# A change to a kernel

A Trainium2 kernel in raw Bass. Each change is traced through the code before it is run; then its result is given, and at the end why.

## The inputs

The reference program's inputs, by name, type and shape:

~~~text
L0_attn_x: float32 [4, 1024, 128]
L0_attn_Wq: float32 [128, 128]
L0_attn_Wk: float32 [128, 128]
L0_attn_Wv: float32 [128, 128]
L0_attn_Wf1: float32 [128, 8]
L0_attn_Wf2: float32 [8, 128]
L0_attn_Wg: float32 [128, 16]
L0_attn_Wo1: float32 [128, 8]
L0_attn_Wo2: float32 [8, 128]
L0_attn_ln_w: float32 [128]
L0_attn_Wout: float32 [128, 128]
L0_ffn_w_router: float32 [16, 128]
L0_ffn_gate_up_proj: float32 [16, 128, 512]
L0_ffn_down_proj: float32 [16, 256, 128]
L0_ffn_w_gate: float32 [256, 128]
L0_ffn_w_up: float32 [256, 128]
L0_ffn_w_down: float32 [128, 256]
~~~

## The kernel

This version passes the check below. Parts that the changes do not touch are left out, as marked.

~~~python
import numpy as np
import concourse.bass as bass
from concourse import mybir
from contextlib import ExitStack
F32 = mybir.dt.float32
I32 = mybir.dt.int32
U32 = mybir.dt.uint32
ALU = mybir.AluOpType
ACT = mybir.ActivationFunctionType
AX = mybir.AxisListType
B, N, D = 4, 1024, 128
H = 16
HD = D // H
C = 32
P = 128
NOUT = (N + 2) // 3
L2 = -(-NOUT // C)
L1 = (N - C * L2) // C
T1 = C * L1
SKIP = (N - NOUT) - T1
NT = L1 + L2
ROWS = 3 * L2
LN_EPS = 1e-5
NORM_EPS = 1e-12
E, F = 16, 256
COLS = P * HD
HALF = COLS // 2
assert T1 + C * L2 == N and SKIP >= 0
U = 2
# ... lines 30 to 37 left out
    def __init__(self, t, first, n, g0, base):
        self.t, self.first, self.n, self.g0, self.base = t, first, n, g0, base
OTHERS = Tokens("others", [j for j in range(ROWS) if j % 3], 2 * B * (N // 3))
MIXED = Tokens("mixed", [j for j in range(ROWS) if j % 3 == 0], B * NOUT)
def row_valid():
    tok = 3 * L2 * (np.arange(P)[:, None] % C) - 3 * SKIP + np.arange(ROWS)[None, :]
    return (tok >= 0) & (tok < N)
def tokens_of(t):
    tok = 3 * L2 * (np.arange(P)[:, None] % C) - 3 * SKIP + np.asarray(t.rows)[None, :]
    return np.where((tok >= 0) & (tok < N), N * (np.arange(P)[:, None] // C) + tok, 0)
def constants():
# ... lines 49 to 68 left out
    parts["prefer"] = np.tile(E - np.arange(E)[None, :], (P, 1))
    parts["steps128"] = np.tile(P * np.arange(OTHERS.n)[None, :], (P, 1))
    parts["tileno"] = np.tile(np.arange(OTHERS.tiles)[None, :], (P, 1))
# ... lines 72 to 76 left out
CONST, AT = constants()
FF, Y, K, PP, VV = range(5)
HEAD = AT["diag8"][1]
GROUPS = [(L1 - 1, L1)]
GROUPS += [(max(hi - 4, 0), hi) for hi in range(L1 - 1, 0, -4)]
GROUPS += [(max(hi - 4, L1), hi) for hi in range(NT, L1, -4)]
QGROUPS = [(4 * g, min(4 * g + 4, L2)) for g in range(-(-L2 // 4))]
OGROUPS = [(4 * g, 4 * g + 4) for g in range((L2 - 3) // 4)] + [(L2 - 3, L2 - 1), (L2 - 1, L2)]
NG, NQ, NO = len(GROUPS), len(QGROUPS), len(OGROUPS)
def tile_of(step):
    return L1 - 1 - step if step < L1 else L1 + NT - 1 - step
NEED = [next(i for i in range(NT) if tile_of(i) == hi - 1) for lo, hi in GROUPS]
EARLY = 3
NORMED = {i: EARLY + i for i in range(NG - EARLY)}
# ... lines 91 to 139 left out
FIRST = [("xT", 0, 0), ("K", 0, 2), ("low", 0, 7), ("xT", 1, 1), ("K", 1, 3), ("wfo", 0, 7), ("squares", 0, 6),
# ... lines 141 to 144 left out
    def put(kind, n, b):
        at[kind, n] = (b, count[b])
        count[b] += 1
# ... lines 148 to 153 left out
PORT, PORT_FIRST, PORT_ALL = ports()
def spread(ap, *shape):
    return ap.to_broadcast([P, *shape])
def build(nc, a, out, xs, ys, scr):
    ctx = ExitStack()
    with ctx:
        def sb(name, shape, dt=F32):
            return ctx.enter_context(nc.sbuf_tensor(name, shape, dt))
        def sem(name):
            return ctx.enter_context(nc.semaphore(name))
        V, S, G, T = nc.vector, nc.scalar, nc.gpsimd, nc.tensor
        normed = nc.dram_tensor("normed", (B, N, D), F32).ap()
        slots = nc.dram_tensor("slot_rows", ((MIXED.tiles + 1) * P, 2 * D + 1), F32).ap()
# ... lines 167 to 195 left out
        at += 2 * 4 * HD * (HD + 1)
        ch_o = early[:, 0:HD * C * 4].rearrange("p (i c v) -> p i c v", i=HD, c=C)
        PIECE = HALF // (HD * HD)
        ENDS = (0, C // 2, C - 4, C)
        PIECE_AT = max(i for i in range(NT) for kind, n in uses(i) if kind == "rk") + 2
# ... lines 201 to 203 left out
        xf = sb("xf", [P, ROWS, D])
        steps = sb("steps", [P, NT, 5, P])
        qT = sb("qT", [P, L2 * P])
        gateT = sb("gateT", [P, L2 * P])
        wqkv = sb("wqkv", [P, 3, D])
        wgs = sb("wgs", [P, H])
        wge = sb("wge", [P, D])
        wlow = sb("wlow", [P, 2, HD])
        wlowT = sb("wlowT", [HD, 2, P])
        wup = sb("wup", [HD, 2, D])
        wfo = sb("wfo", [P, 2, D])
        wout = sb("wout", [P, D])
        lnw = sb("lnw", [P, 1])
        state = sb("state", [P, 2, HALF])
        grown = sb("grown", [P, 3, 2, HALF])
        decayed, work = grown[:, 0], grown[:, 1:3].rearrange("p e h x -> p h e x")
        work_all = grown[:, 1:3].rearrange("p e h x -> p (e h x)")
        uv = sb("uv", [P, 2, 2, HALF])
        ucopy, vterm = uv[:, 0], uv[:, 1]
        mv = sb("mv", [P, NT, 2])
        rstd = sb("rstd", [P, NT])
        shift = sb("shift", [P, NT])
        rk = sb("rk", [P, NT * H])
        stats = gateT[:, 0:NT * 6].rearrange("p (s x) -> p s x", x=6)
        osq = early[:, 0:L2 * P]
        rstd2 = sb("rstd2", [P, L2])
        ps = [ctx.enter_context(nc.psum_tensor(f"ps{i}", [P, 2, HALF], F32)) for i in range(4)]
        bank = [ps[i // 2][:, i % 2, :] for i in range(8)]
        s_cst, s_cst2, s_xf, s_wa = sem("s_const"), sem("s_const_rest"), sem("s_xf"), sem("s_low_weights")
        s_wkv, s_wq = sem("s_key_value_weights"), sem("s_query_weights")
        s_x = [sem(f"s_x_part{k}") for k in range(4)]
        s_wl = sem("s_wout_lnw")
        s_zero, s_xfz = sem("s_zeros"), sem("s_xf_zeroed")
        s_st, s_mv, s_sd, s_rs, s_xn = sem("s_stats"), sem("s_mv"), sem("s_std"), sem("s_rstd"), sem("s_xn")
        s_lns, s_xna, s_xst, s_rows, s_rowz = (sem("s_ln_shift"), sem("s_xn_act"), sem("s_xn_stored"), sem("s_rows_in"),
                                               sem("s_rows_zeroed"))
        s_filled = [sem(f"s_filled{b}") for b in range(8)]
        s_taken = [sem(f"s_taken{b}") for b in range(8)]
        s_wge = sem("s_wge")
        s_sq, s_nm, s_rk, s_rke = sem("s_ksq"), sem("s_normmax"), sem("s_rk"), sem("s_rk_spread")
        s_gk, s_y, s_yk, s_p = sem("s_gk"), sem("s_y"), sem("s_yk"), sem("s_p")
        two = lambda n: [sem(f"{n}{h}") for h in (0, 1)]
        s_state, s_prod, s_red, s_term = two("s_state"), two("s_prod"), two("s_red"), two("s_term")
        s_add, s_dec, s_uc, s_bp, s_ba = two("s_add"), two("s_dec"), two("s_uc"), two("s_bp"), two("s_ba")
        s_usum, s_uterm = two("s_usum"), two("s_uterm")
        s_bc = sem("s_bcopy")
        s_min, s_bin = sem("s_matrices_in"), sem("s_sums_in")
        s_mout, s_bout, s_sout = sem("s_m_out"), sem("s_b_out"), sem("s_s_out")
        s_cm, s_cb, s_ca = sem("s_chain_mul"), sem("s_chain_sums"), sem("s_chain_state")
        s_chout = sem("s_chain_out")
        s_cp, s_co, s_ce = sem("s_chain_pieces"), sem("s_chain_copied"), sem("s_chain_end_copied")
        s_vd, s_q = two("s_vd"), two("s_q")
        s_o, s_og, s_centred, s_osq = sem("s_o"), sem("s_og"), sem("s_centred"), sem("s_osq")
        s_var, s_sd2, s_rs2, s_at, s_x1 = sem("s_var"), sem("s_std2"), sem("s_rstd2"), sem("s_at"), sem("s_x1")
        gu = steps[:].rearrange("p a b c -> p (a b c)")[:, 0:E * 2 * F]
        dw = steps[:].rearrange("p a b c -> p (a b c)")[:, E * 2 * F:E * 3 * F]
        wnat = sb("wnat", [P, 7, D])
        wT_all = sb("wT", [P, 6 * P + E])
        wT = wT_all[:, 0:6 * P].rearrange("p (k x) -> p k x", k=6)
        wT_rest, wrT = wT_all[:, 4 * P:], wT_all[:, 6 * P:]
        uv_all = uv[:].rearrange("p a b c -> p (a b c)")
        wnat_all = wnat[:].rearrange("p k d -> p (k d)")
        rooms = [early[:, L2 * P:]]
        def take(n, dt=F32):
            k = next(k for k, r in enumerate(rooms) if r.shape[1] >= n)
            piece, rooms[k] = rooms[k][:, 0:n], rooms[k][:, n:]
            return piece if dt == F32 else piece.bitcast(dt)
        fb = {}
        assert ch_end + OTHERS.n * D + HALF <= L2 * COLS
        late = [early[:, ch_end + j * D:ch_end + (j + 1) * D] for j in range(OTHERS.n)]
        for t in (MIXED, OTHERS):
            q = {}
            fb[t.name] = q
            if t is OTHERS:
                back_at = L2 * COLS - rooms[0].shape[1]
                q["back"] = take(t.n * D)
                rooms = [early[:, nm:2 * nm], early[:, 2 * nm + nb:2 * nm + 2 * nb]]
                q["rows"] = late
                q["shared"] = late
                held = (decayed.rearrange("p a b -> p (a b)"), vterm.rearrange("p a b -> p (a b)"),
                        state[:].rearrange("p a b -> p (a b)"))
                q["scaled"] = [r[:, k * D:(k + 1) * D] for r in held for k in range(2 * HALF // D)][0:t.n]
                q["lg"] = take(t.n * E)
            else:
                w = 2 * D + 1
                rows, sent = take(t.n * D), take(t.n * w)
                q["rows"] = q["shared"] = [rows[:, j * D:(j + 1) * D] for j in range(t.n)]
                q["sent"] = [sent[:, j * w:(j + 1) * w] for j in range(t.n)]
                q["scaled"] = [r[:, 0:D] for r in q["sent"]]
                q["token"] = sent.rearrange("p (n d) -> p n d", d=w)[:, :, D]
                q["base"] = sent.rearrange("p (n d) -> p n d", d=w)[:, :, D + 1:]
                q["lg"] = take(t.n * E)
            q["r_te"], q["oh"] = take(t.tiles * E), take(t.n * E)
            for name in ("r_tot", "r_inc", "r_a", "r_keep"):
                q[name] = take(t.n * E)
            for name in ("r_nt", "r_ti", "r_ts", "r_one"):
                q[name] = take(E)
            q["r_tf"] = take(t.tiles)
            q["score"] = sb("score_" + t.name, [P, t.n])[:]
# ... lines 303 to 310 left out
        def xT_route(g):
            lo, hi = OTHERS.groups[g]
            return wnat_all[:, 0:(hi - lo) * P]
# ... lines 314 to 316 left out
        def og_of(j):
            g = next(g for g, (lo, hi) in enumerate(OGROUPS) if j < hi)
            at = (j - OGROUPS[g][0]) * P
            return og[g][:, at:at + P]
        def xT_shared(t, g):
            lo, hi = t.groups[g]
            return work_all[:, 0:(hi - lo) * P] if t is OTHERS else work_all[:, lo * P:hi * P]
# ... lines 324 to 330 left out
        e_xT = left[:, 2 * U * D:2 * U * (P + D)].rearrange("p (b u d) -> p b u d", b=2, u=U)
        DEEP = 4
        e_row = steps[:].rearrange("p a b c -> p (a b c)")[:, L1 * 5 * P:L1 * 5 * P + DEEP * U * (2 * D + 1)
                                                           ].rearrange("p (b u d) -> p b u d", b=DEEP, u=U)
        e_to = sb("e_to", [P, MIXED.tiles // U, U], I32)
        e_y = sb("e_y", [P, 2, U, P])
        e_sg = rk[:].rearrange("p (u d) -> p u d", u=U)
        e_h, e_hT = sb("e_h", [P, U, F]), sb("e_hT", [P, U, F])
        xnT = [e_h[:].rearrange("p u f -> p (u f)"), e_hT[:].rearrange("p u f -> p (u f)")]
        yk_at = e_y[:].rearrange("p b u d -> p (b u d)")
        b_x, b_h = bank[6][:, 0:U * P], bank[7]
        def b_gu(run, b):
            return (bank[0], bank[1]) if b and run is not RUNS[1] else (bank[4], bank[5])
        def b_y(run, b):
            return bank[6][:, U * P:] if run is RUNS[1] else bank[2 + (b if run is RUNS[2] else 0)][:, 0:U * P]
        b_gate, b_up, b_tok = (bank[0], bank[2]), (bank[1], bank[3]), bank[7]
        def b_xT(t, g):
            return bank[3] if t is MIXED and g == 0 else bank[6]
        b_var = bank[0]
        NW = -(-L2 // 3)
        def b_out_of(b):
            lo, hi = 3 * b, min(3 * b + 3, L2)
            return lo, hi, bank[4 + b][:, 0:(hi - lo) * (D + E)].rearrange("p (s x) -> p s x", x=D + E)
        b_rank = {OTHERS.name: (bank[4], bank[5]), MIXED.name: (bank[4], bank[5])}
        s_wf = sem("s_ffn_weights")
        s_we = sem("s_expert_weights")
        s_xz = sem("s_slots_zeroed")
        s_fst, s_fmv, s_fsd, s_frs, s_fn = (sem("s_f_stats"), sem("s_f_mv"), sem("s_f_std"), sem("s_f_rstd"),
                                            sem("s_f_normed"))
        s_flc, s_lgs, s_wc, s_wx = sem("s_logits"), sem("s_logits_scaled"), sem("s_router_centred"), sem("s_wout_scaled")
        s_fsh, s_mxs = sem("s_f_shift"), sem("s_max_scaled")
        s_ft, s_fx, s_fgu = sem("s_f_transposed"), sem("s_f_xT"), sem("s_f_gate_up")
        s_fsg, s_fh, s_fy, s_fa = sem("s_f_silu"), sem("s_f_h"), sem("s_f_y"), sem("s_f_added")
        s_link = sem("s_route_link")
        s_oh, s_rank, s_mx, s_score = sem("s_onehot"), sem("s_rank"), sem("s_max"), sem("s_score")
        s_idx, s_te, s_sc, s_scat = sem("s_slots"), sem("s_tile_experts"), sem("s_scaled"), {t: sem("s_scattered_" + t) for t in fb}
        s_ei, s_et, s_ex, s_eg, s_es = (two("s_e_in"), sem("s_e_transposed"), sem("s_e_xT"), sem("s_e_gate_up"),
                                        sem("s_e_silu"))
        s_eh, s_eht, s_ehc, s_ey, s_eo, s_ew = (sem("s_e_h"), sem("s_e_h_transposed"), sem("s_e_hT"), sem("s_e_y"),
                                                sem("s_e_out"), two("s_e_written"))
        s_gat, s_fin, s_out = two("s_gathered"), sem("s_final"), sem("s_out")
        s_to, s_sent, s_none = sem("s_e_tokens"), two("s_e_sent"), sem("s_no_row")
        s_row = [sem(f"s_e_rows{b}") for b in range(DEEP)]
        SETS = (OTHERS, MIXED)
        AHEAD = 14
        VAR_HALF = OGROUPS[1][1]
        TB = {OTHERS.name: 0, MIXED.name: OTHERS.n}
        GA = {OTHERS.name: 0, MIXED.name: len(OTHERS.groups)}
        both = OTHERS.tiles // U
        BESIDE = 11
        RUNS = [Run(OTHERS, 0, BESIDE, 0, (0, 0)),
                Run(OTHERS, BESIDE, both - BESIDE, BESIDE, ((BESIDE + 1) // 2, BESIDE // 2)),
                Run(MIXED, 0, MIXED.tiles // U, both, ((BESIDE + 1) // 2 + both - BESIDE, BESIDE // 2))]
        block = ctx.enter_context(nc.Block())
        ORDER = [s for lo, hi in GROUPS for s in range(lo, hi)]
        LN_BATCH = [5, 21]
        def ln_batch(n):
            at = ORDER.index(GROUPS[n][0])
            return 1 + sum(at >= x for x in LN_BATCH)
        BEGIN, SHARED_EVERY, PAIRS_FROM, PAIR_EVERY = 3, 5, 33, 3
        NOG = len(OTHERS.groups)
        def wide_of(n):
            lo, hi = GROUPS[n]
            return (hi - lo) * P
        def tiles3(ap, n):
            return ap[:, 0:wide_of(n)].rearrange("p (s x) -> p s x", x=P)
        def taken(kind, n):
            b, k = PORT[kind, n]
            return s_taken[b], k + 1
        def slot(lo, hi, k):
            return steps[:, lo:hi, k, :]
        def cols(ap, lo, hi):
            return ap[:, lo * P:hi * P].rearrange("p (s x) -> p s x", x=P)
        def psum(b, lo, hi):
            return bank[b][:, 0:(hi - lo) * P].rearrange("p (s x) -> p s x", x=P)
        def rows_of(ap, t, lo, hi):
            if t is MIXED:
                return ap[:, 3 * lo:3 * hi - 2:3, :]
            return ap[:, 3 * lo // 2:3 * hi // 2, :].rearrange("p (r q) d -> p r q d", q=3)[:, :, 1:3, :]
        def tiles_of(ap, t):
            if t is MIXED:
                return ap.rearrange("p (r d) -> p r d", d=D)
            return ap.rearrange("p (r q d) -> p r q d", q=2, d=D)
        def over_pairs(run, pair):
            for k in range(run.n):
                pair(0, k, run.n - 1 - k)
        REGION = ((0, L1), (L1, L2))
        def per_col(tile, k, n, h, w):
            x = slice(h * P // 2, (h + 1) * P // 2) if w == HD else slice(0, P)
            ap = steps[:, slice(tile, tile + 1) if type(tile) is int else bass.ds(tile, 1), k:k + n, x].rearrange("p t e x -> p (t e) x")
            return ap.unsqueeze(3).to_broadcast([P, n, P * 4 // w, w])
        def wide(ap, w):
            return ap.rearrange("p (e x w) -> p e x w", e=1, w=w)
        def routed(t):
            return (xs[t.name].rearrange("(m p) d -> p m d", p=P), ys[t.name].rearrange("(m p) d -> p m d", p=P))
        def pairs_in_out(engine, run):
            x_in, y_out = routed(run.t)
            def load(i, k):
                if type(i) is not int or i + k >= 2:
# ... lines 430 to 445 left out
            def x_tokens(b, lo, hi):
                if lo < L1:
                    return a["x"][b, 0:T1, :].rearrange("(c s) d -> c s d", s=L1)[:, lo:hi, :]
                return a["x"][b, T1:, :].rearrange("(c s) d -> c s d", s=L2)[:, lo - L1:hi - L1, :]
# ... lines 450 to 496 left out
            def pairs_of(ap):
                return ap.rearrange("g (r q) d -> g r q d", q=3)[:, :, 1:3, :]
# ... lines 499 to 557 left out
            def load_one(i):
                sp.wait_ge(s_et, i + run.g0)
                sp.dma_start(e_in[:, 0], x_in[:, bass.ds((i + run.first) * U, U), :]).then_inc(s_ei[0], 16)
            def store_one(i):
                sp.wait_ge(s_eo, i + (run.g0 + 2))
                sp.dma_start(y_out[:, bass.ds((i + run.first) * U, U), :], e_y[:, 0]).then_inc(s_ew[0], 16)
# ... lines 564 to 606 left out
        def _(act):
# ... lines 608 to 614 left out
            def score(t):
                if t is MIXED:
                    act.wait_ge(s_mxs, 1)
                else:
                    act.wait_ge(s_mx, 1)
                S.activation(fb[t.name]["score"], mx_mixed[:] if t is MIXED else fb[t.name]["mx"], ACT.Sigmoid
                             ).then_inc(s_score, 1)
            def row_std(b):
                q = fb[MIXED.name]
                lo, hi, sums = b_out_of(b)
                act.wait_ge(s_fmv, hi)
                S.activation(q["rstd"][:, lo:hi], q["mv"][:, lo:hi, 1], ACT.Sqrt, bias=eps[:]).then_inc(s_fsd, 1)
            def mixed_rows(b):
                q = fb[MIXED.name]
                lo, hi, sums = b_out_of(b)
                act.wait_ge(s_fsh, b + 1)
                for j in range(lo, hi):
                    S.activation(q["rows"][j], xf[:, MIXED.rows[j]], ACT.Identity, scale=q["rstd"][:, j:j + 1],
                                 bias=shift_mixed[:, j:j + 1]).then_inc(s_fn, 1)
            def std(lo, hi):
                act.wait_ge(s_mv, hi)
                S.activation(rstd[:, lo:hi], mv[:, lo:hi, 1], ACT.Sqrt, bias=eps[:]).then_inc(s_sd, 1)
# ... lines 637 to 643 left out
            def evict(kind, n, dst, func=ACT.Copy, cols=HALF, rows=P):
                b, k = PORT[kind, n]
                act.wait_ge(s_filled[b], k + 1)
                src = bank[b][0:rows, 0:cols]
                S.activation(dst, src, func).then_inc(s_taken[b], 1)
            def evict_slot(kind, n, k, func):
                lo, hi = GROUPS[n]
                b, at = PORT[kind, n]
                act.wait_ge(s_filled[b], at + 1)
                S.activation(slot(lo, hi, k), tiles3(bank[b], n), func).then_inc(s_taken[b], 1)
            def k_square(n):
                lo, hi = GROUPS[n]
                act.wait_ge(*taken("K", n))
                S.activation(slot(lo, hi, PP), slot(lo, hi, K), ACT.Square).then_inc(s_sq, 1)
            def k_norm(n):
                lo, hi = GROUPS[n]
                evict("squares", n, rk[:, lo * H:hi * H], ACT.Sqrt, (hi - lo) * H)
# ... lines 661 to 766 left out
            def states_out(k):
                lo, hi = ENDS[k:k + 2]
                act.wait_ge(s_ca, C + 1 + hi)
                S.activation(ch_o[:, :, lo:hi, :], ch_s[:, lo:hi].rearrange("p c v i -> p i c v"), ACT.Copy).then_inc(s_co, 1)
            def shared_rows(t, g):
                lo, hi = t.groups[g]
                act.wait_ge(s_ft, GA[t.name] + g + 1)
                S.activation(xT_shared(t, g), b_xT(t, g)[:, 0:(hi - lo) * P], ACT.Copy).then_inc(s_fx, 1)
# ... lines 775 to 835 left out
            def copy_x(run, i, k, b):
                act.wait_ge(s_et, i + (k + run.g0 + 1))
                S.activation(e_xT[:, b], b_x.rearrange("p (u d) -> p u d", u=U), ACT.Copy).then_inc(s_ex, 1)
            def silu(run, i, k, u, b):
                act.wait_ge(s_eg, i * U + ((k + run.g0) * U + u + 1))
                if type(i) is not int or i + k + run.g0:
                    act.wait_ge(s_eh, i * U + ((k + run.g0 - 1) * U + u + 1))
                S.activation(e_sg[:, u], b_gu(run, b)[u][:, 0:F], ACT.Silu).then_inc(s_es, 1)
            def copy_h(run, i, k):
                act.wait_ge(s_eht, i + (k + run.g0 + 1))
                S.activation(e_hT[:], b_h.rearrange("p (u x) -> p u x", u=U), ACT.Copy).then_inc(s_ehc, 1)
            def copy_y(run, i, k, b, written):
                act.wait_ge(s_ey, i + (k + run.g0 + 1))
                act.wait_ge(s_ew[b], written)
                S.activation(e_y[:, b], b_y(run, b).rearrange("p (u d) -> p u d", u=U), ACT.Copy).then_inc(s_eo, 1)
# ... lines 851 to 870 left out
                for u in range(U):
                    silu(run, 0, 0, u, 0)
                if run is RUNS[0]:
                    piece(5)
                over_pairs(run, pair)
            act.sem_inc(s_eo, 1)
            shared(OTHERS)
            pairs(RUNS[0])
            run = RUNS[1]
            def v_term(i, h):
                act.wait_ge(s_red[h], i + NT)
                tile = i + L1
                for v in range(4):
                    ins = S.activation(vterm[:, h].rearrange("p (x v) -> p x v", v=4)[:, :, v],
                                       steps[:, bass.ds(tile, 1), VV, :].rearrange("p a x -> p (a x)"),
                                       ACT.Copy, scale=c["diag8"][:, 4 * h + v:4 * h + v + 1])
                ins.then_inc(s_vd[h], 1)
            def step(i, begins, ends, more=True):
                if ends:
                    for u in range(U):
                        silu(run, i, -1, u, 0)
                v_term(i, 1)
                if begins:
                    copy_x(run, i, 0, 0)
                if ends:
                    copy_h(run, i, -1)
                if more:
                    v_term(i + 1, 0)
                if ends:
                    copy_y(run, i, -1, 0, i * 16 + 16 * run.base[0])
            v_term(0, 0)
            step(0, True, False)
            for i in range(1, run.n):
                step(i, True, True)
            step(run.n, False, True)
            for i in range(run.n + 1, L2 - 1):
                step(i, False, False)
            step(L2 - 1, False, False, more=False)
            S.activation(rstd2[:, 0:1], eps[:], ACT.Sqrt)
            def squares_of(g):
                lo, hi = OGROUPS[g]
                act.wait_ge(s_centred, g + 1)
                S.activation(osq[:, lo * P:hi * P], bank[4 + g][:, 0:(hi - lo) * P], ACT.Square).then_inc(s_osq, 1)
            def token_std(part, lo, hi):
                act.wait_ge(s_var, part + 1)
                S.activation(rstd2[:, lo:hi], b_var[:, lo:hi], ACT.Sqrt, bias=eps[:]).then_inc(s_sd2, 1)
            squares_of(0)
            squares_of(1)
            token_std(0, 0, VAR_HALF)
            squares_of(2)
            squares_of(3)
            token_std(1, VAR_HALF, L2)
            row_std(0)
            mixed_rows(0)
            row_std(1)
            mixed_rows(1)
            shared_rows(MIXED, 0)
            row_std(2)
            mixed_rows(2)
            row_std(3)
            shared(MIXED)
            pairs(RUNS[2])
        def pool_tt(dst, src, tile, k, h, w):
            tile = tile if type(tile) is int else G.snap(tile)
            return G.tensor_tensor(wide(dst, w), wide(src, w), per_col(tile, k, 1, h, w), ALU.mult)
        @block.gpsimd
        def _(pool):
            G.memset(zeros[:], 0.0).then_inc(s_zero, 1)
            G.memset(eps[:], LN_EPS).then_inc(s_zero, 1)
            G.memset(xf[:], 0.0).then_inc(s_xfz, 1)
            G.memset(no_row[:, 0:D], 0.0).then_inc(s_none, 1)
            G.memset(no_row[:, D:], float(B * N)).then_inc(s_none, 1)
            pool.wait_ge(s_wa, 80)
            G.tensor_copy(wge[:].rearrange("p (h i) -> p h i", i=HD),
                          wgs[:].unsqueeze(2).to_broadcast([P, H, HD])).then_inc(s_wge, 1)
            def scatter_tile(t, j):
                q, m = fb[t.name], t is MIXED
                pool.wait_ge(s_sc, TB[t.name] + j + 1 + m)
                G.indirect_dma_start(slots if m else xs[t.name],
                                     bass.IndirectOffsetOnAxis(ap=q["idx"][:, j:j + 1].bitcast(U32), axis=0),
                                     q["sent" if m else "scaled"][j], None).then_inc(s_scat[t.name], 16)
            def gather(t, lo, hi, part):
                q = fb[t.name]
                for k in (0, 1):
                    pool.wait_ge(s_ew[k], 16 * (RUNS[2].base[k] + 1))
                for j in range(lo, hi):
                    pool.wait_ge(s_o, next(g + 1 for g, (_, end) in enumerate(OGROUPS) if back_at + (j + 1) * D <= end * COLS))
                    G.indirect_dma_start(q["back"][:, j * D:(j + 1) * D], None, ys[t.name],
                                         bass.IndirectOffsetOnAxis(ap=q["idx"][:, j:j + 1].bitcast(U32), axis=0)
                                         ).then_inc(s_gat[part], 16)
            def gate_keys(n):
                lo, hi = GROUPS[n]
                pool.wait_ge(*taken("rk", n))
                pool.wait_ge(*taken("G", n))
                G.tensor_tensor(slot(lo, hi, PP), slot(lo, hi, Y), slot(lo, hi, K), ALU.mult).then_inc(s_gk, 1)
            def y_of(n):
                lo, hi = GROUPS[n]
                pool.wait_ge(s_gk, n + 1)
                pool.wait_ge(*taken("F", n))
                G.tensor_tensor(slot(lo, hi, Y), slot(lo, hi, PP), slot(lo, hi, FF), ALU.mult).then_inc(s_y, 1)
            def y_keys(n):
                lo, hi = GROUPS[n]
# ... lines 973 to 976 left out
                G.tensor_tensor(tiles3(yk_at, n), slot(lo, hi, Y), slot(lo, hi, K), ALU.mult).then_inc(s_yk, 1)
            def p_of(n):
                lo, hi = GROUPS[n]
                pool.wait_ge(*taken("c", n))
                G.tensor_tensor(slot(lo, hi, PP), slot(lo, hi, PP), slot(lo, hi, Y), ALU.subtract).then_inc(s_p, 1)
            gate_keys(0)
            y_of(0)
            y_keys(0)
            gate_keys(1)
            p_of(0)
            y_of(1)
            y_keys(1)
            for h in (0, 1):
                pool.sem_inc(s_bp[h], 1)
            def v_times_u(h, step):
                if step in NEED:
                    pool.wait_ge(*taken("V", NEED.index(step)))
                pool.wait_ge(s_uc[h], step + 2)
                pool.wait_ge(s_ba[h], step + 1)
                pool_tt(vterm[:, h], ucopy[:, h], tile_of(step), VV, h, HD).then_inc(s_bp[h], 1)
            def add_u_term(h, step):
                pool.wait_ge(s_uterm[h], step + 1)
                G.tensor_tensor(decayed[:, h], decayed[:, h], work[:, h, 1], ALU.add).then_inc(s_add[h], 1)
            for i in range(1, NT + 1):
                coming = NEED.index(i + 2) if i + 2 in NEED[2:] else None
                add_u_term(1, i - 1)
                if coming is not None:
                    gate_keys(coming)
                if i in NEED[1:]:
                    p_of(NEED.index(i))
                add_u_term(0, i - 1)
                if coming is not None:
                    y_of(coming)
                for h in (1, 0):
                    v_times_u(h, i - 1)
                if coming is not None:
                    y_keys(coming)
                if i in (2, 3, 4):
                    G.memset(xa_all if i == 2 else early[:, late0 + (i - 3) * OTHERS.n * D // 2:
                                                         late0 + (i - 2) * OTHERS.n * D // 2], 0.0).then_inc(s_rowz, 1)
            first = NT + 2
            SCATTER_AT = [j + 2 if j < 4 else SHARED_EVERY * (j // 4) + j % 4 + 1 for j in range(OTHERS.n)]
            def starts_out(k):
                cols = slice(4 * ENDS[k], 4 * ENDS[k + 1])
                if k < 2:
                    pool.wait_ge(s_co, k + 1)
                else:
                    pool.wait_ge(s_ce, 1)
                G.dma_start(scr["s"].rearrange("(l i) x -> l i x", i=HD)[:, :, cols],
                            ch_o[:, :, ENDS[k]:ENDS[k + 1], :].rearrange("l i c v -> l i (c v)")).then_inc(s_sout, 16)
            def starts_in(lo, hi):
                cols = slice(4 * ENDS[lo], 4 * ENDS[hi])
                pool.wait_ge(s_sout, 16 * hi)
                pool.wait_ge(s_mout, 32)
                pool.wait_ge(s_scat[OTHERS.name], 16 * OTHERS.n)
                G.dma_start(state[:].rearrange("p v (b x) -> p (v b) x", b=B)[:, :, cols],
                            scr["s"].rearrange("(g q) x -> q g x", q=P)[:, :, cols]).then_inc(s_chout, 16)
            pool.wait_ge(s_xz, 48)
            pool.wait_ge(s_idx, 1)
            for m in range(1, 2 * C):
                r, i = (m - 1) // C, (m - 1) % C
                pool.wait_ge(s_bin, 32 * (r + 1))
                if m > 2:
                    pool.wait_ge(s_ca, m - 2 + (m - 3) // C + 1)
                G.tensor_copy(ch_pr[:, m % 2, :, :, HD], ch_b[r][:, :, i, :]).then_inc(s_cb, 1)
                if m in SCATTER_AT:
                    scatter_tile(OTHERS, SCATTER_AT.index(m))
                if m == C + ENDS[1] + 5:
                    starts_out(0)
                if m == C + ENDS[1] + 9:
                    starts_in(0, 1)
                if m == C + ENDS[2] + 2:
                    starts_out(1)
            starts_out(2)
            starts_in(1, 3)
            pool.wait_ge(s_scat[OTHERS.name], 16 * OTHERS.n)
            for h in (0, 1):
                pool.sem_inc(s_q[h], 1)
            for i in range(L2):
                tile = i + L1
                for h in (0, 1):
                    pool.wait_ge(s_state[h], i + (first + 1))
                    pool_tt(decayed[:, h], state[:, h], tile, FF, h, 4).then_inc(s_dec[h], 1)
                for h in (0, 1):
                    pool.wait_ge(s_state[h], i + (first + 2))
                    G.tensor_tensor(qs[:, i, h],
                                    state[:, h].rearrange("p (x v) -> p x v", v=4),
                                    qT[:, i * P:(i + 1) * P].unsqueeze(2).to_broadcast([P, P, 4]),
                                    ALU.mult).then_inc(s_q[h], 1)
            gather(OTHERS, 0, AHEAD, 0)
            q, run = fb[MIXED.name], RUNS[2]
            def tokens(k):
                b = k % DEEP
                pool.wait_ge(s_row[b], 16 * (k // DEEP + 1))
                G.tensor_copy(e_to[:, k], e_row[:, b, :, D]).then_inc(s_to, 1)
            pool.wait_ge(s_xz, 48)
            pool.wait_ge(s_idx, 2)
            for g, (lo, hi) in enumerate(MIXED.groups):
                pool.wait_ge(s_fa, GA[MIXED.name] + g + 1)
                for j in range(lo, hi):
                    scatter_tile(MIXED, j)
            gather(OTHERS, AHEAD, OTHERS.n, 1)
            tokens(0)
            tokens(1)
            for k in range(run.n):
                if k + 2 < run.n:
                    tokens(k + 2)
                pool.wait_ge(s_to, k + 1)
                pool.wait_ge(s_eo, k + run.g0 + 2)
                for u in range(U):
                    G.indirect_dma_start(out_rows, bass.IndirectOffsetOnAxis(ap=e_to[:, k, u:u + 1].bitcast(U32), axis=0),
                                         e_y[:, k % 2, u], None, bounds_check=B * N - 1, oob_is_err=False
                                         ).then_inc(s_sent[k % 2], 16)
        @block.vector
        def _(dve):
            chained = [0]
            def settle():
                dve.wait_ge(s_link, chained[0])
            def later(ins):
                chained[0] += 1
                ins.then_inc(s_link, 1)
            def link(ins):
                later(ins)
                settle()
            def row_stats(lo, hi):
                q = fb[MIXED.name]
                dve.wait_ge(s_x1, hi)
                for j in range(lo, hi):
                    V.bn_stats(q["stats"][:, j], xf[:, MIXED.rows[j]]).then_inc(s_fst, 1)
            def row_means(lo, hi):
                q = fb[MIXED.name]
                for j in range(lo, hi):
                    dve.wait_ge(s_fst, j + 1)
                    V.bn_aggr(q["mv"][:, j], q["stats"][:, j]).then_inc(s_fmv, 1)
# ... lines 1111 to 1118 left out
            def centre_router():
                dve.wait_ge(s_wf, 80)
                link(V.bn_stats(wr_stats[0:E, 0:6], wnat[0:E, 6]))
                link(V.bn_aggr(wr_stats[0:E, 6:8], wr_stats[0:E, 0:6]))
                V.tensor_scalar(wnat[0:E, 6], wnat[0:E, 6], wr_stats[0:E, 6:7], None, ALU.subtract).then_inc(s_wc, 1)
# ... lines 1124 to 1194 left out
            def te_of(q):
                return q["r_te"][0:1].rearrange("p (m e) -> p m e", e=E)
# ... lines 1197 to 1262 left out
            def gate(run, i, k, b):
                if type(i) is not int or i + k + run.g0:
                    dve.wait_ge(s_eht, i + (k + run.g0))
                for u in range(U):
                    dve.wait_ge(s_es, i * U + ((k + run.g0) * U + u + 1))
                    V.tensor_tensor(e_h[:, u], e_sg[:, u], b_gu(run, b)[u][:, F:], ALU.mult).then_inc(s_eh, 1)
# ... lines 1269 to 1274 left out
            def ln_scale(batch):
                lo, hi = ([0] + LN_BATCH + [NT])[batch:batch + 2]
                dve.wait_ge(s_sd, batch + 1)
                V.reciprocal(rstd[:, lo:hi], rstd[:, lo:hi]).then_inc(s_rs, 1)
                dve.wait_ge(s_rs, batch + 1)
            def ln_shift(batch):
                lo, hi = ([0] + LN_BATCH + [NT])[batch:batch + 2]
                V.scalar_tensor_tensor(shift[:, lo:hi], mv[:, lo:hi, 0], -1.0, rstd[:, lo:hi], ALU.mult, ALU.mult
                                       ).then_inc(s_lns, 1)
            def norm(n):
                for s in range(*GROUPS[n]):
                    at = ORDER.index(s)
                    V.tensor_scalar(xr[s], xr[s], mv[:, at, 0:1], rstd[:, at:at + 1], ALU.subtract,
                                    ALU.mult).then_inc(s_xn, 1)
# ... lines 1289 to 1295 left out
            def keys(n):
                lo, hi = GROUPS[n]
                b, k = PORT["rk", n]
                dve.wait_ge(s_filled[b], k + 1)
                V.tensor_tensor(slot(lo, hi, K), slot(lo, hi, K), tiles3(bank[b], n), ALU.mult).then_inc(s_taken[b], 1)
            def c_keys(n):
                lo, hi = GROUPS[n]
                b, k = PORT["c", n]
                dve.wait_ge(s_filled[b], k + 1)
                V.tensor_tensor(slot(lo, hi, PP), slot(lo, hi, PP), tiles3(bank[b], n), ALU.mult).then_inc(s_taken[b], 1)
# ... lines 1306 to 1320 left out
            ROUTE_FROM = 22
            assert NT - ROUTE_FROM == 10
            def begin(h):
                V.tensor_copy(bank[2 * h].rearrange("p (x w) -> p x w", w=HD),
                              c["diag8"].unsqueeze(1).to_broadcast([P, P // 2, HD])).then_inc(s_state[h], 1)
# ... lines 1326 to 1345 left out
            def products(h, tile, ready, w):
                dve.wait_ge(s_state[h], ready)
                st = state[:, h].unsqueeze(1).to_broadcast([P, 2, HALF]).rearrange("p e (x w) -> p e x w", w=w)
                V.tensor_tensor(work[:, h].rearrange("p e (x w) -> p e x w", w=w), st, per_col(tile, Y, 2, h, w),
                                ALU.mult).then_inc(s_prod[h], 1)
            def grow(h, tile, ready):
                dve.wait_ge(s_state[h], ready)
                st = bank[2 * h].unsqueeze(1).to_broadcast([P, 3, HALF]).rearrange("p e (x w) -> p e x w", w=HD)
                V.tensor_tensor(grown[:, :, h].rearrange("p e (x w) -> p e x w", w=HD), st, per_col(tile, FF, 3, h, HD),
                                ALU.mult).then_inc(s_prod[h], 1)
# ... lines 1356 to 1372 left out
            def y_term(h, i):
                dve.wait_ge(s_red[h], i + 1)
                V.tensor_tensor(wide(bank[2 * h], HD), wide(bank[2 * h], HD), per_col(tile_of(i), K, 1, h, HD),
                                ALU.mult).then_inc(s_term[h], 1)
            def next_state(h, i, dst):
                dve.wait_ge(s_term[h], i + 1)
                dve.wait_ge(s_add[h], i + 1)
                V.tensor_tensor(dst, bank[2 * h], decayed[:, h], ALU.add).then_inc(s_state[h], 1)
# ... lines 1381 to 1390 left out
            def step(h, i):
                if i in NEED:
                    dve.wait_ge(s_yk, NEED.index(i) + 1)
                grow(h, tile_of(i), i + 1 + (i >= L1))
# ... lines 1395 to 1400 left out
            for i in range(1, NT + 1):
                u_term(1, i - 1)
                y_term(1, i - 1)
                if i == 1:
                    c_keys(1)
                u_term(0, i - 1)
                move_on(1, i)
                y_term(0, i - 1)
                if i < NT:
                    step(1, i)
                move_on(0, i)
                if i < NT:
                    step(0, i)
                    front(i)
            dve.wait_ge(s_xf, 16 * 3 * B)
            for h in (0, 1):
                dve.wait_ge(s_state[h], NT + 2)
            def beside(m):
                if 0 <= m < SHARED_EVERY * NOG:
                    g, at = m // SHARED_EVERY, m % SHARED_EVERY
                    if at in (0, 1):
                        shared_h(OTHERS, g, at)
                    elif at == 3:
                        shared_add(OTHERS, g)
                elif (m - PAIRS_FROM) % PAIR_EVERY == 0 and 0 <= (m - PAIRS_FROM) // PAIR_EVERY < BESIDE:
                    k = (m - PAIRS_FROM) // PAIR_EVERY
                    gate(RUNS[0], 0, k, k % 2)
            V.memset(ch_s[:, 0], 0.0).then_inc(s_ca, 1)
            for h in (0, 1):
                dve.wait_ge(s_uc[h], NT + 1)
            for r, n in ((0, C), (1, C - 1)):
                if r:
                    dve.wait_ge(s_ca, C + 1)
                    V.tensor_copy(ch_s[:, 0], ch_s[:, C]).then_inc(s_ca, 1)
                for i in range(n):
                    m = r * C + i + 1
                    dve.wait_ge(s_cp, (m - 1) // PIECE + 1)
                    dve.wait_ge(s_ca, m + r)
                    V.tensor_tensor(ch_pr[:, m % 2, :, :, 0:HD],
                                    ch_t[(m - 1) // PIECE % 2][:, i % PIECE].unsqueeze(1).to_broadcast([P, 4, HD, HD]),
                                    ch_s[:, i].unsqueeze(2).to_broadcast([P, 4, HD, HD]), ALU.mult).then_inc(s_cm, 1)
                    dve.wait_ge(s_cm, m)
                    dve.wait_ge(s_cb, m)
                    V.tensor_reduce(ch_s[:, i + 1], ch_pr[:, m % 2], AX.X, ALU.add).then_inc(s_ca, 1)
                    beside(m - BEGIN)
            dve.wait_ge(s_ca, 2 * C + 1)
            V.tensor_copy(ch_o[:, :, ENDS[2]:, :], ch_s[:, ENDS[2]:C].rearrange("p c v i -> p i c v")).then_inc(s_ce, 1)
            for k in range((2 * C - 1 - BEGIN - PAIRS_FROM) // PAIR_EVERY + 1, BESIDE):
                gate(RUNS[0], 0, k, k % 2)
            dve.wait_ge(s_chout, 32)
            for h in (0, 1):
                dve.sem_inc(s_state[h], 1)
            r0 = NT + 3
            products(0, L1, r0, 4)
            products(1, L1, r0, 4)
            update(0, L1, NT + 1, 4)
            def gated(g):
                lo, hi = OGROUPS[g]
                dve.wait_ge(s_o, g + 1)
                V.tensor_tensor(cols(og[g], 0, hi - lo), psum(4 + g, lo, hi), cols(gateT, lo, hi), ALU.mult).then_inc(s_og, 1)
            def token_scales(part, lo, hi):
                dve.wait_ge(s_sd2, part + 1)
                V.reciprocal(rstd2[:, lo:hi], rstd2[:, lo:hi]).then_inc(s_rs2, 1)
                dve.wait_ge(s_rs2, part + 1)
            def step(i, ends, first_gated=False):
                products(0, i + L1, i + r0, 4)
                update(1, i + (L1 - 1), i + NT, 4, i)
                if ends:
                    gate(RUNS[1], i, -1, 0)
                products(1, i + L1, i + r0, 4)
                if first_gated:
                    gated(0)
                update(0, i + L1, i + (NT + 1), 4, i + 1)
            for i in range(1, RUNS[1].n + 1):
                step(i, True)
            i = L2 - 1
            for k in range(RUNS[1].n + 1, i):
                step(k, False, k == L2 - 2)
            products(0, i + L1, i + r0, 4)
            update(1, i + (L1 - 1), i + NT, 4, i)
            products(1, i + L1, i + r0, 4)
            gated(1)
            update(0, i + L1, i + (NT + 1), 4, i + 1)
            update(1, NT - 1, NT + L2, 4, L2)
            lg_mixed = fb[MIXED.name]["lg"]
            def added(lo, hi, sums, at):
                for j in range(lo, hi):
                    row = xf[:, MIXED.rows[j]]
                    V.scalar_tensor_tensor(row, sums[:, j - at, 0:D], rstd2[:, j:j + 1], row, ALU.mult, ALU.add
                                           ).then_inc(s_x1, 1)
            def rows_of_bank(b):
                lo, hi, sums = b_out_of(b)
                dve.wait_ge(s_at, b + 1)
                V.tensor_tensor(lg_mixed.rearrange("p (n e) -> p n e", e=E)[:, lo:hi], sums[:, :, D:],
                                rstd2[:, lo:hi].unsqueeze(2).to_broadcast([P, hi - lo, E]), ALU.mult).then_inc(s_lgs, 1)
                added(lo, lo + 1, sums, lo)
                if b:
                    row_scales(b - 1)
                added(lo + 1, hi, sums, lo)
                row_stats(lo, hi)
                row_means(lo, hi)
# ... lines 1502 to 1516 left out
            def others_out(lo, hi):
                V.tensor_tensor(rows_of(xf, OTHERS, lo, hi), rows_of(xf, OTHERS, lo, hi),
                                tiles_of(fb[OTHERS.name]["back"], OTHERS)[:, lo // 2:hi // 2], ALU.add).then_inc(s_fin, 1)
# ... lines 1520 to 1542 left out
        def _(pe):
            def port(kind, n):
                b, k = PORT[kind, n]
                if k:
                    pe.wait_ge(s_taken[b], k)
                return bank[b]
            def filled(kind, n, ins):
                ins.then_inc(s_filled[PORT[kind, n][0]], 1)
# ... lines 1551 to 1585 left out
            def head_sum(n):
                pe.wait_ge(s_yk, n + 1)
                filled("c", n, T.matmul(port("c", n)[:, 0:wide_of(n)], c["block"], yk_at[:, 0:wide_of(n)],
                                        start=True, stop=True))
# ... lines 1590 to 1605 left out
            def gates(g):
                lo, hi = QGROUPS[g]
                pe.wait_ge(*taken("xaT", g))
                filled("gate", g, T.matmul(port("gate", g)[:, 0:(hi - lo) * P], wfo[:, 1], gateT[:, lo * P:hi * P],
                                           start=True, stop=True))
# ... lines 1611 to 1627 left out
            def out_transpose(n):
                pe.wait_ge(s_wl, 32)
                filled("woT", n, T.transpose(port("woT", n)[:, 0:P], wout[:], c["ident"]))
            def out_router(n):
                pe.wait_ge(*taken("woT", n))
                filled("woR", n, T.matmul(port("woR", n)[:, 0:E], woutT, wrT, start=True, stop=True))
            def out_centred(n):
                pe.wait_ge(s_cst2, 16)
                pe.wait_ge(s_wx, 1)
                pe.wait_ge(*taken("woR", n))
                filled("woC", n, T.matmul(port("woC", n)[:, 0:D + E], c["centre"], wide_out[:], start=True, stop=True))
# ... lines 1639 to 1798 left out
            def next_experts(run, i, k):
                for u in range(U):
                    pe.reg_mov(now[u], then[u])
                pe.load(then, fb[run.t.name]["te"][0:1, bass.ds(i * 4 + (k + run.first) * 4, U)])
# ... lines 1803 to 1833 left out
                def loaded(i, k):
                    return i * 8 + 16 * (k // 2 + 1 + run.base[k % 2])
# ... lines 1836 to 1859 left out
            run = RUNS[1]
            def forward(i, h):
                pe.wait_ge(s_prod[h], i + (NT + 1))
                T.matmul(bank[2 * h + 1], c["block"], work[:, h, 1], start=True, stop=True)
                T.matmul(bank[2 * h], c["minus"], work[:, h, 0], start=True, stop=False)
                pe.wait_ge(s_vd[h], i + 1)
                T.matmul(bank[2 * h], c["block"], vterm[:, h], start=False, stop=True).then_inc(s_red[h], 1)
            def step(i, begins, ends):
                forward(i, 0)
                if begins:
                    pe.wait_ge(s_eo, i + run.g0)
                    x_transposes(run, i, 0, 0, i * 16 + 16 * (run.base[0] + 1))
                    next_experts(run, i, 0)
                forward(i, 1)
                if ends:
                    h_transposes(run, i, -1)
                if begins:
                    for u in range(U):
                        gate_up(run, i, 0, 0, u)
                if ends:
                    down(run, i, -1, now if begins else then)
            pe.wait_ge(s_eo, run.g0 + 1)
            step(0, True, False)
            for i in range(1, run.n):
                step(i, True, True)
            step(run.n, False, True)
            def output(g):
                lo, hi = OGROUPS[g]
                for h in (0, 1):
                    pe.wait_ge(s_q[h], hi + 1)
                for odd in (0, 1):
                    heads = c["pair"][:, (1 - odd) * H:(3 - odd) * H]
                    for m in range(HD // 2):
                        v = 2 * m + odd
                        ins = T.matmul(bank[4 + g][m * 2 * H:(m + 1) * 2 * H, 0:(hi - lo) * P], heads,
                                       qs[:, lo:hi, v // 4, :, v % 4], start=not odd, stop=bool(odd),
                                       tile_position=(0, m * 2 * H))
                ins.then_inc(s_o, 1)
            def centred(g):
                lo, hi = OGROUPS[g]
                pe.wait_ge(s_og, g + 1)
                T.matmul(bank[4 + g][:, 0:(hi - lo) * P], c["centre"], og[g], start=True, stop=True).then_inc(s_centred, 1)
            def out_of(b):
                lo, hi, sums = b_out_of(b)
                pe.wait_ge(s_osq, b + 1)
                pe.wait_ge(s_og, next(g + 1 for g, (_, end) in enumerate(OGROUPS) if hi <= end))
                for j in range(lo, hi):
                    ins = T.matmul(sums[:, j - lo], og_of(j), wide_out[:], start=True, stop=True)
                ins.then_inc(s_at, 1)
            def variances(lo, hi):
                for g, (first, end) in enumerate(OGROUPS):
                    if lo <= first < hi:
                        pe.wait_ge(s_osq, g + 1)
                        for s in range(first, end):
                            ins = T.matmul(b_var[:, s:s + 1], osq[:, s * P:(s + 1) * P], c["share"], start=True, stop=True)
                ins.then_inc(s_var, 1)
            assert run.n + 1 <= L2 - 2 and NO == NW == 4
            for i in range(run.n + 1, L2 - 2):
                for h in (0, 1):
                    forward(i, h)
            for i in (L2 - 2, L2 - 1):
                output(i - L2 + 2)
                for h in (0, 1):
                    forward(i, h)
            pe.wait_ge(s_eo, run.g0 + run.n + 1)
            pe.wait_ge(s_bc, 2)
            centred(0)
            centred(1)
            pe.wait_ge(*taken("woC", 0))
            out_of(0)
            pe.wait_ge(s_state[0], NT + 3 + L2)
            variances(0, VAR_HALF)
            output(2)
            output(3)
            out_of(1)
            centred(2)
            centred(3)
            variances(VAR_HALF, L2)
            out_of(2)
            out_of(3)
            shared(MIXED)
            pe.wait_ge(s_fa, GA[MIXED.name] + len(MIXED.groups))
            pe.wait_ge(s_idx, 2)
            pairs(RUNS[2])
_NAMES = {
    "L0_attn_x": "x", "L0_attn_Wq": "Wq", "L0_attn_Wk": "Wk", "L0_attn_Wv": "Wv", "L0_attn_Wf1": "Wf1",
    "L0_attn_Wf2": "Wf2", "L0_attn_Wg": "Wg", "L0_attn_Wo1": "Wo1", "L0_attn_Wo2": "Wo2",
    "L0_attn_ln_w": "ln_w", "L0_attn_Wout": "Wout", "L0_ffn_w_router": "w_router",
    "L0_ffn_gate_up_proj": "gate_up_proj", "L0_ffn_down_proj": "down_proj", "L0_ffn_w_gate": "w_gate",
    "L0_ffn_w_up": "w_up", "L0_ffn_w_down": "w_down",
}
def kernel(**inputs):
    import concourse.bacc as bacc
    from concourse.bass_utils import run_bass_kernel_spmd
    nc = bacc.Bacc("TRN2", target_bir_lowering=False, num_devices=1)
    arrays, aps = {}, {}
    for name, short in _NAMES.items():
        arrays[short] = np.ascontiguousarray(inputs[name])
    arrays["const"] = CONST
    for short, v in arrays.items():
        aps[short] = nc.dram_tensor(short, v.shape, F32, kind="ExternalInput").ap()
    out = nc.dram_tensor("out", (B, N, D), F32, kind="ExternalOutput").ap()
    xs = {t.name: nc.dram_tensor("xs_" + t.name, ((t.tiles + 1) * P, D), F32).ap() for t in (OTHERS, MIXED)}
    ys = {t.name: nc.dram_tensor("ys_" + t.name, ((t.tiles + 1) * P, D), F32).ap() for t in (OTHERS, MIXED)}
    scr = {"m": [nc.dram_tensor(f"chain_m{r}", (B * P, COLS // B), F32).ap() for r in (0, 1)],
           "b": [nc.dram_tensor(f"chain_b{r}", (B * P, COLS // B), F32).ap() for r in (0, 1)],
           "s": nc.dram_tensor("chain_s", (P * HD, C * 4), F32).ap()}
    build(nc, aps, out, xs, ys, scr)
    r = run_bass_kernel_spmd(nc, [arrays], core_ids=[0])
    return r.results[0]["out"]
~~~

## The check

Each version is built for the chip and then run in the instruction-level simulator with its race detector on. The run must end, and the outputs must be finite and agree with the reference within bounds. A version can fail by a data race, a semaphore race, a deadlock, NaN or inf, wrong values, a read of memory that it has not written, or a refusal by the build. The simulator fills memory that was never written with NaN and refuses most reads of bytes that still belong to an earlier tile.

## Change 1, to the kernel above

~~~diff
--- before.py
+++ after.py
@@ -250,7 +250,7 @@
         s_min, s_bin = sem("s_matrices_in"), sem("s_sums_in")
         s_mout, s_bout, s_sout = sem("s_m_out"), sem("s_b_out"), sem("s_s_out")
         s_cm, s_cb, s_ca = sem("s_chain_mul"), sem("s_chain_sums"), sem("s_chain_state")
-        s_chout = sem("s_chain_out")
+        s_chout, s_part = sem("s_chain_out"), [sem(f"s_s_out{k}") for k in range(3)]
         s_cp, s_co, s_ce = sem("s_chain_pieces"), sem("s_chain_copied"), sem("s_chain_end_copied")
         s_vd, s_q = two("s_vd"), two("s_q")
         s_o, s_og, s_centred, s_osq = sem("s_o"), sem("s_og"), sem("s_centred"), sem("s_osq")
@@ -377,7 +377,7 @@
         TB = {OTHERS.name: 0, MIXED.name: OTHERS.n}
         GA = {OTHERS.name: 0, MIXED.name: len(OTHERS.groups)}
         both = OTHERS.tiles // U
-        BESIDE = 11
+        BESIDE = 12
         RUNS = [Run(OTHERS, 0, BESIDE, 0, (0, 0)),
                 Run(OTHERS, BESIDE, both - BESIDE, BESIDE, ((BESIDE + 1) // 2, BESIDE // 2)),
                 Run(MIXED, 0, MIXED.tiles // U, both, ((BESIDE + 1) // 2 + both - BESIDE, BESIDE // 2))]
@@ -917,10 +917,10 @@
             squares_of(0)
             squares_of(1)
             token_std(0, 0, VAR_HALF)
+            row_std(0)
             squares_of(2)
             squares_of(3)
             token_std(1, VAR_HALF, L2)
-            row_std(0)
             mixed_rows(0)
             row_std(1)
             mixed_rows(1)
@@ -1023,10 +1023,11 @@
                 else:
                     pool.wait_ge(s_ce, 1)
                 G.dma_start(scr["s"].rearrange("(l i) x -> l i x", i=HD)[:, :, cols],
-                            ch_o[:, :, ENDS[k]:ENDS[k + 1], :].rearrange("l i c v -> l i (c v)")).then_inc(s_sout, 16)
+                            ch_o[:, :, ENDS[k]:ENDS[k + 1], :].rearrange("l i c v -> l i (c v)")).then_inc(s_part[k], 16)
             def starts_in(lo, hi):
                 cols = slice(4 * ENDS[lo], 4 * ENDS[hi])
-                pool.wait_ge(s_sout, 16 * hi)
+                for k in range(lo, hi):
+                    pool.wait_ge(s_part[k], 16)
                 pool.wait_ge(s_mout, 32)
                 pool.wait_ge(s_scat[OTHERS.name], 16 * OTHERS.n)
                 G.dma_start(state[:].rearrange("p v (b x) -> p (v b) x", b=B)[:, :, cols],
@@ -1048,7 +1049,8 @@
                 if m == C + ENDS[2] + 2:
                     starts_out(1)
             starts_out(2)
-            starts_in(1, 3)
+            starts_in(1, 2)
+            starts_in(2, 3)
             pool.wait_ge(s_scat[OTHERS.name], 16 * OTHERS.n)
             for h in (0, 1):
                 pool.sem_inc(s_q[h], 1)
@@ -1447,7 +1449,7 @@
             V.tensor_copy(ch_o[:, :, ENDS[2]:, :], ch_s[:, ENDS[2]:C].rearrange("p c v i -> p i c v")).then_inc(s_ce, 1)
             for k in range((2 * C - 1 - BEGIN - PAIRS_FROM) // PAIR_EVERY + 1, BESIDE):
                 gate(RUNS[0], 0, k, k % 2)
-            dve.wait_ge(s_chout, 32)
+            dve.wait_ge(s_chout, 48)
             for h in (0, 1):
                 dve.sem_inc(s_state[h], 1)
             r0 = NT + 3
@@ -1917,13 +1919,15 @@
             for i in range(run.n + 1, L2 - 2):
                 for h in (0, 1):
                     forward(i, h)
-            for i in (L2 - 2, L2 - 1):
-                output(i - L2 + 2)
-                for h in (0, 1):
-                    forward(i, h)
+            output(0)
+            for h in (0, 1):
+                forward(L2 - 2, h)
+            output(1)
+            forward(L2 - 1, 0)
+            centred(0)
+            forward(L2 - 1, 1)
             pe.wait_ge(s_eo, run.g0 + run.n + 1)
             pe.wait_ge(s_bc, 2)
-            centred(0)
             centred(1)
             pe.wait_ge(*taken("woC", 0))
             out_of(0)
~~~

### Trace

1. The diff, in order.
 - New semaphores `s_part[0..2]`.
 - `BESIDE` 11→12, which changes `RUNS` lengths and bases.
 - Scalar: `row_std(0)` moves ahead of `squares_of(2)`.
 - Pool: `starts_out(k)` increments `s_part[k]`, and `starts_in` waits on `s_part`.
 - Pool: `starts_in(1, 3)` becomes `(1, 2)` and `(2, 3)`.
 - Vector: the `s_chout` wait goes from 32 to 48.
 - Tensor: the last two steps are unrolled, with `centred(0)` (bank 4) between `forward(10, 0)` and `forward(10, 1)`.

2. Sizes. NOUT=342, L2=11, L1=21, NT=32, ENDS=(0,16,28,32). OGROUPS=(0,4),(4,8),(8,10),(10,11), so VAR_HALF=8. The body of `Tokens` is left out. The count 2728 over tiles of 128 with 16 experts suggests 38 tiles, so `both`=19. RUNS[1].n then goes from 8 to 7. The assert `run.n + 1 <= L2 - 2 and NO == NW == 4` held before at 9<=9 on that count, and holds at 8<=9.

3. Semaphores. The printed declarations come to about 152, and three more stay under the 256 on the core, of which some are reserved, that the Trainium skill gives on its title page "Trainium Kernel Development and Optimization". Space for the names is likely not a problem.

4. Chain-state DMAs. `starts_out(0)` comes at m=53, `starts_in(0, 1)` at m=57, `starts_out(1)` at m=62, `starts_out(2)` after the loop. Each `starts_out(k)` writes DRAM columns 4*ENDS[k]:4*ENDS[k+1]: 0:64, 64:112, 112:128. Each `starts_in(k, k+1)` reads exactly those columns after `pool.wait_ge(s_part[k], 16)`. "DMA: Bandwidth & Descriptors" says only the full 16 means that all data landed; each semaphore has one DMA, so no other increment can fill its count. The destination columns in `state` are disjoint among the three.

5. Does the Vector engine count the right number? `s_chout` receives 3×16=48, and `dve.wait_ge(s_chout, 48)` needs all three. The shared count is safe because only its total is awaited. No printed line still waits on `s_sout`; a wait in the left-out sync lines cannot be excluded, but none is visible.

6. Is `ch_o` free when `osq` overwrites the same bytes (early 0:1408 against 0:1024)? Pool waited all three `s_part` before issuing the loads, the loads raise `s_chout`, Vector waits 48 and then increments `s_state`, and products, forwards, outputs and `s_centred` follow before `squares_of`. That chain covers every read of `ch_o`.

7. `BESIDE`=12, Vector side. `beside(m - 3)` sees arguments -2..60, so gates fall at 33,36,…,60: k=0..9. The tail loop starts at (64-1-3-33)//3+1=10 and now runs k=10 and 11. Twelve gates, each once. The chain and `s_ce` copy come before the tail, so the added gate delays only the `s_chout` wait.

8. Buffer bases. RUNS[0] uses buffers 0 and 1 six times each. RUNS[1].base=(6,6), and it uses only buffer 0, seven times. RUNS[2].base=(6+7, 6)=(13,6). The copy-out wait in RUNS[1] at i=1 is 16+96=112, seven units, while `gather` waits 16*(base+1): both agree with one initial unit plus six (or 13) stores. The initial unit itself is in left-out lines. `loaded` uses the same bases, so RUNS[2] starts at 13 and 6 earlier loads, as counted.

9. The parity of the last pair changes. Pair 10 used `b_gu` banks 4,5; pair 11 has b=1 and uses banks 0,1. Can `forward(0, 0)`, which writes banks 1 and 0, collide with `silu` or `gate` of pair 11 still reading them? Tensor has `pe.wait_ge(s_eo, run.g0 + 1)`, that is 13, before `step(0, True, False)`. Scalar gives one initial increment and one per `copy_y`, so 13 means that pair 11's output was copied. That copy waits on `s_ey`, behind the down products, the transposed hidden rows and both gates. The readers of banks 0,1 are therefore finished, and bank 2, which holds pair 11's y, has been read as well.

10. Input and hidden buffers across the run boundary. `load_one(0)` waits `s_et` ≥12, so pair 11 has been transposed, and pair 10, the last user of `e_in[:, 0]`, earlier. `gate` at i=1, k=-1 waits `s_eht` ≥ 12, pair 11's transposes, before rewriting `e_h`. `e_y[:, 0]` is guarded by `written`. No stale count appears. The bodies of `pair`, `pairs` and `piece`, including what `run.n-1-k` steers, are left out.

11. Loop ends with n=7. Scalar: steps 0, 1..6, 7 ending, 8 and 9, then 10. Vector: 1..7 ending, then 8 and 9 with `first_gated` at 9. Tensor: 0, 1..6, 7, then range(8,9), then 9 and 10. All three engines cover 0..10, and the last hidden rows are consumed at step 7 before `output(0)` writes bank 4.

12. `centred(0)` early: deadlock? Tensor: output(0), forward(9,0), forward(9,1), output(1), forward(10,0), centred(0), forward(10,1). `centred(0)` waits `s_og` ≥1, from `gated(0)` in Vector step 9, which needs `s_o` ≥1 from output(0), already issued. `forward(10, 0)` needs `products(0, 31)`, later than `gated(0)` on Vector. So the wait is already behind it. Vector's `gated(1)` needs output(1), earlier on Tensor too; nothing closes a cycle.

13. `centred(0)` and the two waits it now precedes. `s_eo` ≥20 guards bank 6, which pair 18's y occupies; bank 4 is not involved. `s_bc` concerns copied sums whose code is left out; bank 4 has already been written by output(0) on the same engine, so the new matmul opens no bank earlier than before. Reading of bank 4 by `gated(0)` ends with `s_og`. `start=True` clears only bank 4, and no group is open there. `c["centre"]` was awaited through `s_cst2` in `out_centred`; that call's position is not printed, though `woC` belongs to the early ports.

14. `row_std(0)` early. Scalar now waits `s_fmv` ≥3 before `squares_of(2)`. Those increments come from Vector's `rows_of_bank(0)`, which needs `s_at` ≥1 (`out_of(0)`: `s_osq` and `s_og`, groups 0 only) and `rstd2` 0:3, from `token_std(0, 0, 8)`, just before on Scalar. On Tensor `out_of(0)` and `variances(0, 8)` precede `output(2)`. Intrinsically nothing in bank 0's rows needs squares 2 or 3.

15. Would Vector place `token_scales(1, …)` before `rows_of_bank(0)`? Then `s_sd2` ≥2 would hang on `squares_of(2)`. The order is in left-out lines 1502 to 1516. The split at VAR_HALF exists so early banks can go ahead on part 0, so the safe order is the likelier one; `gated(2)`/`gated(3)` on either side does no harm, as they wait only on Tensor's `output`. Later, `row_scales(0)` receives its value sooner, never later.

16. Weighing. The state DMAs, bases, bank change and moved matmul close on printed lines. The riskiest new access is `forward(0, 0)` over banks 0,1 after pair 11, closed by `pe.wait_ge(s_eo, run.g0 + 1)`. The remaining doubt is a hang through `row_std(0)` or an unseen schedule of pairs. The forecast is a pass.

Verdict before the run: it passes the check (chance of passing: 82 in 100).

### Result

The version passed the check.

## Why change 1 passed

A near version failed with a semaphore race:

~~~text
SemaphoreRace: Pool (I-2216) waits for semaphore $175 s_s_out >= 32, which can be met by Pool (I-2208) (incremented it to 32) and also by Pool (I-2213) (incremented it to 48): on hardware the wait may pass after either.
~~~

From that version to this one:

~~~diff
--- before.py
+++ after.py
@@ -251,5 +251,5 @@
         s_mout, s_bout, s_sout = sem("s_m_out"), sem("s_b_out"), sem("s_s_out")
         s_cm, s_cb, s_ca = sem("s_chain_mul"), sem("s_chain_sums"), sem("s_chain_state")
-        s_chout = sem("s_chain_out")
+        s_chout, s_part = sem("s_chain_out"), [sem(f"s_s_out{k}") for k in range(3)]
         s_cp, s_co, s_ce = sem("s_chain_pieces"), sem("s_chain_copied"), sem("s_chain_end_copied")
         s_vd, s_q = two("s_vd"), two("s_q")
@@ -1024,8 +1024,9 @@
                     pool.wait_ge(s_ce, 1)
                 G.dma_start(scr["s"].rearrange("(l i) x -> l i x", i=HD)[:, :, cols],
-                            ch_o[:, :, ENDS[k]:ENDS[k + 1], :].rearrange("l i c v -> l i (c v)")).then_inc(s_sout, 16)
+                            ch_o[:, :, ENDS[k]:ENDS[k + 1], :].rearrange("l i c v -> l i (c v)")).then_inc(s_part[k], 16)
             def starts_in(lo, hi):
                 cols = slice(4 * ENDS[lo], 4 * ENDS[hi])
-                pool.wait_ge(s_sout, 16 * hi)
+                for k in range(lo, hi):
+                    pool.wait_ge(s_part[k], 16)
                 pool.wait_ge(s_mout, 32)
                 pool.wait_ge(s_scat[OTHERS.name], 16 * OTHERS.n)
~~~

The delicate place is the split second load. `starts_in(1, 2)` is now issued after `starts_out(2)`, so Pool's stores 1 and 2 to `scr["s"]` may both be in flight when it must know that store 1 has landed (store 0 was already awaited by `starts_in(0, 1)` at m=57). With `for k in range(lo, hi): pool.wait_ge(s_part[k], 16)`, each semaphore receives one DMA's 16, so only that DMA can meet the wait, and the load reads the columns it wrote (64:112 for k=1).

The near version kept one shared `s_sout` and `pool.wait_ge(s_sout, 16 * hi)`. For `starts_in(1, 2)` that is >= 32, and the message names it: Pool I-2208 raised the semaphore to 32 and I-2213 to 48, so either can satisfy the wait.

The deciding rule is in the message. The Trainium skill's page "DMA: Bandwidth & Descriptors" gives the ground: increments of two DMAs in flight on one semaphore can fill the count before the earlier has landed.

The kernel before change 1 had the same shared semaphore. There `starts_in(0, 1)` waited for 16 at m=57, before `starts_out(1)` at m=62, and `starts_in(1, 3)` waited for the full 48. The shared `s_chout` stays safe because Vector awaits its total of 48. A chip run is not run.

The trace in hindsight. The forecast was right. Step 4 decided it: one DMA per semaphore, columns 0:64, 64:112, 112:128.

Step 6 has false words: "Pool waited all three `s_part` before issuing the loads". `starts_in(0, 1)` waits only on `s_part[0]`, and each later load on its own. All three are covered by Vector's 48, so the conclusion stands.

Step 2 guessed 38 tiles, and steps 8, 10, 13 and 15 partly rested on left-out lines. The pass settles, for the simulator, the doubt of step 15 about a hang through `row_std(0)` and that of step 10 about the pair bodies.

To carry over. When one wait for a total is split into waits for parts of several DMAs already in flight, check that no later DMA's increments on the same semaphore can meet the smaller count.
